# A change to a kernel

A Trainium2 kernel in raw Bass. Each change is traced through the code before it is run; then its result is given, and at the end why.

## The inputs

The reference program's inputs, by name, type and shape:

~~~text
x: float32 [2, 256, 512]
ctx_4096: float32 [2, 512, 512]
L0_attn_Wq: float32 [512, 4096]
L0_attn_bq: float32 [4096]
L0_attn_Wk: float32 [512, 4096]
L0_attn_bk: float32 [4096]
L0_attn_Wv: float32 [512, 4096]
L0_attn_bv: float32 [4096]
L0_attn_Wo: float32 [4096, 512]
L0_attn_bo: float32 [512]
L0_attn_gq: float32 [4096]
L0_attn_gk: float32 [4096]
L0_xattn_x1_scale: float32 [1]
L0_xattn_x1_zp: float32 [1]
L0_xattn_x2_scale: float32 [1]
L0_xattn_x2_zp: float32 [1]
L0_ffn_base_W: float32 [512, 512]
L0_ffn_base_b: float32 [512]
L0_ffn_router_W: float32 [15, 512]
L0_ffn_router_b: float32 [15]
L0_ffn_A: float32 [8, 16, 512]
L0_ffn_B: float32 [8, 512, 16]
L0_ffn_expert_map: int32 [15]
~~~

## The kernel

This version passes the check below. Parts that the changes do not touch are left out, as marked.

~~~python
from contextlib import ExitStack
import concourse.bass as bass
from concourse import mybir
F32 = mybir.dt.float32
F32R = mybir.dt.float32r
BF16 = mybir.dt.bfloat16
I32 = mybir.dt.int32
ALU = mybir.AluOpType
ACT = mybir.ActivationFunctionType
AX = mybir.AxisListType
P = 128
B, S, D = 2, 256, 512
T = B * S
NT = T // P
NC = D // P
SKV = 512
NH, DH = 32, 128
NP = NH // 2
NS = 2 * NH
PW = 2 * DH
INNER = NH * DH
NE, RK, NR = 8, 16, 15
RA = P + NR + 1
EPS_LN, EPS_RMS = 1e-5, 1e-6
ROUND = 12582912.0
WARM_UP = 10
MID = 128.0
QMIN, QMAX = 0.0, 255.0
assert QMIN == 0.0
U1 = 2 * NH
def decoder_layer(nc, x, ctx_t, wk, wq, wv, wo, bk, bq, bv, bo, gk, gq, qscal, ra_w, base_b, router_b, bm_w,
                  expert_map, out):
    st = ExitStack()
    with st:
        def sem(name):
            return st.enter_context(nc.semaphore(name))
        def bank(name, shape, dt=F32):
            return st.enter_context(nc.psum_tensor(name, shape, dt))
        base = (nc.sbuf_base + 63) // 64 * 64
        top = [base]
        def place(name, shape, dt, at=None):
            size = {F32: 4, F32R: 4, BF16: 2, I32: 4}[dt]
            for n in shape[1:]:
                size *= n
            if at is None:
                at = top[0]
                top[0] += (size + 31) // 32 * 32
            return nc.alloc_sbuf_tensor_at(name, shape, dt, offset=at), at
        def here(name, shape, dt, at=None):
            return place(name, shape, dt, at)[0]
# ... lines 51 to 53 left out
        q_all, q_at = place("q_all", [P, NH, T], F32)
# ... lines 55 to 71 left out
        ident_r = here("ident_r", [P, P], F32R)
# ... lines 73 to 91 left out
        qc = here("qc", [P, 8], F32)
        assert top[0] <= nc.sbuf_usable_end, (top[0], nc.sbuf_usable_end)
        half = NT * PW * 4
        acc_k = here("acc_k", [P, T], F32, vh_at + half)
        acc_q = here("acc_q", [P, T], F32, vh_at + half + 2048)
        rkb = here("rkb", [P, T], F32, vl_at + half)
        diag = here("diag", [P, NT, P], F32, vl_at + half + 2048)
        square = here("square", [P, 2, T], F32, pt_at)
        xin = here("xin", [P, NT, D], F32, q_at + (NH - NT) * T * 4)
        KS = T * 4
        ctx_f = here("ctx_f", [P, B * NC, SKV], F32, q_at)
        ctx_k = here("ctx_k", [P, B * NC, SKV], BF16, q_at + 8 * KS)
        xb = here("xb", [P, NT, D], F32, q_at + 12 * KS)
        xb_lo = here("xb_lo", [P, NT, D], F32R, q_at + 12 * KS)
        xb_hi = here("xb_hi", [P, NT, D], F32R, q_at + 16 * KS)
        bo_b = here("bo_b", [P, D], F32, q_at + 20 * KS)
        ctx_kept = nc.dram_tensor("ctx_kept", (P, B * NC, SKV), BF16, kind="Internal").ap()
        x_res = here("x_res", [P, NT, D], F32, k_at)
        rb_b = here("rb_b", [P, NR], F32, k_at + 12 * KS)
        em_i = here("em_i", [P, NR], I32, k_at + 12 * KS + 64)
        bb_b = here("bb_b", [P, D], F32, k_at + 14 * KS)
        wo_30_hi = here("wo_30_hi", [P, D], F32R, k_at + 5 * KS)
        wo_30_lo = here("wo_30_lo", [P, D], F32R, k_at + 6 * KS)
        k_31_hi = here("k_31_hi", [P, T], F32R, k_at + 7 * KS)
        k_31_lo = here("k_31_lo", [P, T], F32R, k_at + 8 * KS)
        q_31_hi = here("q_31_hi", [P, T], F32R, k_at + 9 * KS)
        q_31_lo = here("q_31_lo", [P, T], F32R, k_at + 10 * KS)
        bm_f = here("bm_f", [P, D], F32, k_at + 15 * KS)
        ra_f = here("ra_f", [P, NC * RA], F32, k_at + 16 * KS)
        ctx_q = here("ctx_q", [P, B * NC, SKV], BF16, k_at + 18 * KS)
        xn = here("xn", [P, NT, D], F32, q_at)
        q1t = here("q1t", [P, NT, NC, P], BF16, q_at + 6 * KS)
        corr_hi = here("corr_hi", [P, B, SKV], F32R, q_at + 8 * KS)
        corr_lo = here("corr_lo", [P, B, SKV], F32R, q_at + 4 * KS)
        hw = here("hw", [P, NT, P], F32, q_at + 10 * KS)
        ones_b = here("ones_b", [P, P], BF16, q_at + 11 * KS)
        small_at = q_at + 12 * KS
        emf = here("emf", [P, NR], F32, small_at)
        onehot = here("onehot", [P, NE, NR], F32, small_at + 128)
        logit = here("logit", [P, NT, NR], F32, small_at + 1024)
        pr = here("pr", [P, NT, NR], F32, small_at + 1536)
        top8 = here("top8", [P, NT, 8], F32, small_at + 2048)
        cut = here("cut", [P, NT, NR], F32, small_at + 2304)
        kept = here("kept", [P, NT, NR], F32, small_at + 2560)
        spread = here("spread", [P, NT, NE, NR], F32, small_at + 3072)
        gate = here("gate", [P, NT, NE], F32, small_at + 5120)
        fsm = here("fsm", [P, 3 * NT], F32, small_at + 5376)
        cs = here("cs", [P, NT], F32, small_at + 5888)
        cm = here("cm", [P, NT], F32, small_at + 5952)
        cb = here("cb", [P, NT], F32, small_at + 6016)
        x_bias = here("x_bias", [P, NT], F32, pt_at)
        rsd = here("rsd", [P, NT], F32, small_at + 5632)
        ra_hi = here("ra_hi", [P, NC * RA], F32R, q_at + 16 * KS)
        ra_lo = here("ra_lo", [P, NC * RA], F32R, q_at + 18 * KS)
        bm_hi = here("bm_hi", [P, D], F32R, q_at + 20 * KS)
        bm_lo = here("bm_lo", [P, D], F32R, q_at + 21 * KS)
        wo_last_hi = here("wo_last_hi", [P, D], F32R, q_at + 22 * KS)
        wo_last_lo = here("wo_last_lo", [P, D], F32R, q_at + 23 * KS)
        wo_last_f = here("wo_last_f", [P, D], F32, k_at + 4 * KS)
        o_last_hi = here("o_last_hi", [P, T], F32R, q_at + 24 * KS)
        o_last_lo = here("o_last_lo", [P, T], F32R, q_at + 25 * KS)
        hwt_hi = here("hwt_hi", [P, NT, P], F32R, qh_at)
        hwt_lo = here("hwt_lo", [P, NT, P], F32R, ql_at)
        acc = [bank(f"acc{t}", [P, D]) for t in range(NT)]
        p_v = bank("p_v", [P, 2, PW])
        p_s = bank("p_s", [P, 2, S])
        p_t = bank("p_t", [P, 2, S])
        p_o = bank("p_o", [P, T])
        p_flat = [p_v[:].rearrange("p a b -> p (a b)"), p_s[:].rearrange("p a b -> p (a b)"),
                  p_t[:].rearrange("p a b -> p (a b)"), p_o[:]]
# ... lines 162 to 174 left out
        w_hi_done = sem("w_hi_done")
        w_lo_dve = sem("w_lo_dve")
        w_lo_pool = sem("w_lo_pool")
# ... lines 178 to 208 left out
        ctx_kept_out = sem("ctx_kept_out")
        ctx_back = sem("ctx_back")
        ra_landed = sem("ra_landed")
        x_bo_landed = sem("x_bo_landed")
        bm_landed = sem("bm_landed")
        base_b_landed = sem("base_b_landed")
        router_b_landed = sem("router_b_landed")
        map_landed = sem("map_landed")
        wo_last_landed = sem("wo_last_landed")
        stored = sem("stored")
        ctx_step = sem("ctx_step")
        chain = sem("chain")
        xb_step = sem("xb_step")
        xb_lo_done = sem("xb_lo_done")
        xb_added = sem("xb_added")
        wo_last_hi_done = sem("wo_last_hi_done")
        wo_last_done = sem("wo_last_done")
        x1_ready = sem("x1_ready")
        ones_b_made = sem("ones_b_made")
        ctx_quantised = sem("ctx_quantised")
        col_sums_ready = sem("col_sums_ready")
        col_part_done = sem("col_part_done")
        var_ready = sem("var_ready")
        rstd_ready = sem("rstd_ready")
        coef_ready = sem("coef_ready")
        linear_done = sem("linear_done")
        q1_done = sem("q1_done")
        q1t_ready = sem("q1t_ready")
        q1t_out = sem("q1t_out")
        row_part_done = sem("row_part_done")
        product_ready = sem("product_ready")
        col_lo_done = sem("col_lo_done")
        col_part_added = sem("col_part_added")
        x1_kept = sem("x1_kept")
        row_sums_ready = sem("row_sums_ready")
        x2_done = sem("x2_done")
        x3_normed = sem("x3_normed")
        base_b_added = sem("base_b_added")
# ... lines 247 to 261 left out
        def last_halves():
            return [p_flat[NT - 1][:, 0:PW], acc[1][:, 0:PW]]
        def out_parts():
            whole = [(t, slice(0, D), p_flat[t]) for t in range(NT - 1)]
            return whole + [(NT - 1, slice(g * PW, (g + 1) * PW), half) for g, half in enumerate(last_halves())]
        def peeled(n, first, end):
            return isinstance(n, int) and first <= n < end
        def head(a, h):
            return a[:, bass.ds(h, 1), :].rearrange("p a t -> p (a t)")
        def column(a, h):
            return a[:, bass.ds(h, 1)]
        def parts(n):
            return [w[:, n, 0:NC * DH].rearrange("p (c n) -> p c n", c=NC) for w in (w_hi, w_lo)]
        def pair_parts(n):
            return [w[:, n, :].rearrange("p (c n) -> p c n", c=NC) for w in (w_hi, w_lo)]
        block = st.enter_context(nc.Block())
        @block.sync
        def _(sp):
# ... lines 280 to 285 left out
            def load_heads(w, i, before):
                for r in range(4):
                    sp.wait_ge(w_lo_dve, before + 4 * i + r - 3)
                    sp.dma_start(raw[:, r, :], w[bass.ds(4 * i + r, 1)].rearrange("a p n -> (a p) n")
                                 ).then_inc(w_landed[r], 16)
# ... lines 291 to 304 left out
            def load_wv(pair, c, n):
                sp.dma_start(raw[:, n, :], wv[bass.ds(2 * pair + c, 1)].rearrange("a p n -> (a p) n")
                             ).then_inc(w_landed[n], 16)
            def load_wo(h):
                sp.dma_start(raw[:, 1, :], wo[bass.ds(h, 1)].rearrange("a p n -> (a p) n")
                             ).then_inc(w_landed[1], 16)
            for n in range(4):
                sp.wait_ge(w_lo_dve, U1 - 3 + n if n < 2 else U1 + n - 1)
                load_wv(n // 2, n % 2, n % 2)
            def pair_loads(p):
                for j in range(3 if peeled(p, NP - 1, NP) else 4):
                    if peeled(p, 0, 1) and j < 2:
                        sp.wait_ge(w_lo_dve, U1 + 3 + j)
                    else:
                        sp.wait_ge(w_lo_pool, 4 * p + j - 1 + peeled(p, NP - 1, NP) * (j // 2))
                    if j % 2:
                        load_wo(2 * p + j // 2)
                    else:
                        load_wv(p + 2, j // 2, 0)
# ... lines 324 to 331 left out
            sp.dma_start(ra_f[:], ra_w).then_inc(ra_landed, 16)
            sp.dma_start(bm_f[:], bm_w).then_inc(bm_landed, 16)
            sp.dma_start(bb_b[:], base_b.partition_broadcast(P)).then_inc(base_b_landed, 16)
            sp.dma_start(rb_b[:], router_b.partition_broadcast(P)).then_inc(router_b_landed, 16)
            sp.dma_start(em_i[:], expert_map.partition_broadcast(P)).then_inc(map_landed, 16)
            pair_loads(11)
            sp.wait_ge(scores_ready, 2 * 22)
            sp.wait_ge(ctx_kept_out, 16)
            sp.dma_start(ctx_q[:], ctx_kept).then_inc(ctx_back, 16)
            for p in range(12, NP - 1):
                pair_loads(p)
            pair_loads(NP - 1)
            for n, (t, cols, y) in enumerate(out_parts()):
                sp.wait_ge(out_done, n + 1)
                sp.dma_start(out[t][:, cols], xn[:, t, cols]).then_inc(stored, 16)
            sp.wait_ge(stored, 16 * (NT + 1))
        def column_sums(pe, b):
            if b == 0:
                pe.wait_ge(ctx_back, 16)
                pe.wait_ge(ones_b_made, 1)
            for c in range(NC):
                mm = pe.matmul(p_flat[b], ones_b[:], ctx_q[:, b * NC + c, :], start=(c == 0), stop=(c == NC - 1))
            mm.then_inc(col_sums_ready, 1)
        def add_column_part(pe, t):
            if t % 2 == 0:
                pe.wait_ge(col_lo_done, t // 2 + 1)
            pe.wait_ge(linear_done, t + 1)
            pe.matmul(acc[t][:], ident_r[:], corr_hi[:, t // 2, :], start=False, stop=False, skip_group_check=True)
            pe.matmul(acc[t][:], ident_r[:], corr_lo[:, t // 2, :], start=False, stop=True, skip_group_check=True
                      ).then_inc(col_part_added, 1)
        def transpose_q1(pe, t):
            pe.wait_ge(q1_done, t + 1)
            if t >= 2:
                pe.wait_ge(q1t_out, t - 1)
            for c in range(NC):
                mm = pe.transpose(p_flat[2 + t % 2][:, c * P:(c + 1) * P], xn[:, t, c * P:(c + 1) * P], ident[:])
            mm.then_inc(q1t_ready, 1)
        def quant_product(pe, t):
            pe.wait_ge(q1t_out, t + 1)
            if t >= 2:
                pe.wait_ge(x2_done, t - 1)
            elif t == 1:
                pe.wait_ge(col_lo_done, 2)
            for c in range(NC):
                mm = pe.matmul(p_flat[t % 2], q1t[:, t, c, :], ctx_q[:, t // 2 * NC + c, :], start=(c == 0),
                               stop=(c == NC - 1))
            mm.then_inc(product_ready, 1)
        def row_sums(pe):
            for t in range(NT):
                for c in range(NC):
                    mm = pe.matmul(p_flat[3][:, t:t + 1], q1t[:, t, c, :], ones_b[:, 0:1],
                                   start=(c == 0), stop=(c == NC - 1))
            mm.then_inc(row_sums_ready, 1)
        def transpose_x3(pe, t):
            pe.wait_ge(x3_normed, t + 1)
            for c in range(NC):
                mm = pe.transpose(acc[t][:, c * P:(c + 1) * P], xn[:, t, c * P:(c + 1) * P], ident[:])
            mm.then_inc(x3t_ready, 1)
# ... lines 390 to 421 left out
        def _(pe):
# ... lines 423 to 425 left out
            for t in range(NT):
                pe.wait_ge(ln_done if t % 2 else ln_done_act, t // 2 + 1)
                for c in range(NC):
                    mm = pe.transpose(acc[t][:, c * P:(c + 1) * P], xin[:, t, c * P:(c + 1) * P], ident[:])
# ... lines 430 to 450 left out
            def project(i, r, before):
                u = before + 4 * i + r
                n = r % 2
                pe.wait_ge(w_lo_dve, u + 1)
                if not peeled(u, 0, 2):
                    pe.wait_ge(squared, u - 1)
                hi, lo = parts(n)
                for c in range(NC):
                    pe.matmul(p_flat[2 + n], hi[:, c, :], xnt_hi[:, c, :], start=(c == 0), stop=False)
                    pe.matmul(p_flat[2 + n], lo[:, c, :], xnt_hi[:, c, :], start=False, stop=False)
                    mm = pe.matmul(p_flat[2 + n], hi[:, c, :], xnt_lo[:, c, :], start=False, stop=(c == NC - 1))
                mm.then_inc(proj_ready, 1)
            def sum_squares(sums, dst, n):
                pe.wait_ge(summed, n)
                for t in range(NT):
                    mm = pe.matmul(dst[:, t:t + 1], sums[:, t * P:(t + 1) * P], ones[:, 0:1],
                                   start=True, stop=True)
                mm.then_inc(ssq_ready, 1)
# ... lines 469 to 510 left out
            def transpose_probs(s, b):
                pe.wait_ge(p_normed, s + 1)
                for m in range(2):
                    for a in range(2):
                        mm = pe.transpose(p_t[:, m, a * P:(a + 1) * P],
                                          probs[:, b, a, m * P:(m + 1) * P], ident[:])
                mm.then_inc(pt_ready, 1)
# ... lines 518 to 532 left out
            def project_out(h, b):
                if b == 0:
                    pe.wait_ge(o_lo_done, h + 1)
                    pe.wait_ge(w_lo_pool, 2 * h + 2)
                for t in (2 * b, 2 * b + 1):
                    tt = slice(t * P, (t + 1) * P)
                    pe.matmul(acc[t][:], o_hi[:, tt], wo_hi[:], start=False, stop=False, skip_group_check=True)
                    pe.matmul(acc[t][:], o_lo[:, tt], wo_hi[:], start=False, stop=False, skip_group_check=True)
                    mm = pe.matmul(acc[t][:], o_hi[:, tt], wo_lo[:], start=False, stop=False,
                                   skip_group_check=True)
                if b == 1:
                    mm.then_inc(wo_used, 1)
            def project_last(n):
# ... lines 546 to 552 left out
                for t in (2 * b, 2 * b + 1):
# ... lines 554 to 557 left out
                    if w == 1:
                        mm.then_inc(x1_ready, 1)
            def probs_v(s, within, b, par, half):
                pe.wait_ge(pt_lo_done, s + 1)
                for m in range(2):
                    cols = slice(within * DH, (within + 1) * DH)
                    vh, vl = v_hi[:, par, 2 * b + m, cols], v_lo[:, par, 2 * b + m, cols]
                    dst = p_o[:, half * S:(half + 1) * S]
                    pe.matmul(dst, vh, pt_hi[:, m, :], start=(m == 0), stop=False)
                    pe.matmul(dst, vl, pt_hi[:, m, :], start=False, stop=False)
                    mm = pe.matmul(dst, vh, pt_lo[:, m, :], start=False, stop=(m == 1))
                mm.then_inc(pv_done, 1)
            def pair(p, par, first=False):
                for j in range(4):
                    b = j % 2
                    h = 2 * p + j // 2
                    s = 2 * h + b
                    scores(h + b, 1 - b)
                    transpose_probs(s, b)
                    if first:
                        v_tile(p + 1, j, 1 - par, w_lo_dve, U1 + 4)
                    elif peeled(s, NS - 5, NS - 4):
                        v_tile(p + 1, j, 1 - par, w_lo_pool, 4 * p - 1, range(0, NC - 1))
                    else:
                        v_tile(p + 1, j, 1 - par, w_lo_pool, 4 * p - 1)
                    if not (first and j < 2):
                        project_out(h - 1, b)
                    if j == 0:
                        pe.wait_ge(v_lo_done, 2 * p + 2)
                    probs_v(s, j // 2, b, par, b)
            def last_pair():
                for j in range(4):
                    s = NS - 4 + j
                    if j < 3:
                        scores(NH - 2 + (j + 1) % 2, (j + 1) // 2, s + 1)
                    transpose_probs(s, j % 2)
                    if j == 0:
                        v_tile(NP - 1, 3, 1, w_lo_pool, 0, range(NC - 1, NC))
                    if j == 3:
                        column_sums(pe, 0)
                    if j < 2:
                        project_out(NH - 3, j)
                    if j > 0:
                        project_last(j - 1)
                    if j == 0:
                        pe.wait_ge(v_lo_done, NH - 1)
                    if j == 2:
                        pe.wait_ge(v_lo_done, NH)
                    probs_v(s, j % 2, j // 2, 1, j % 2)
                column_sums(pe, 1)
                project_last(3)
# ... lines 609 to 660 left out
        def _(act):
            def weights_hi(i, r, before, landed):
                u = before + 4 * i + r
                act.wait_ge(w_landed[r], 16 * (landed + i + 1))
                if not peeled(u, 0, 2):
                    act.wait_ge(proj_ready, u - 1)
                act.copy(w_hi[:, r % 2, 0:NC * DH], raw[:, r, :]).then_inc(w_hi_done, 1)
# ... lines 668 to 683 left out
            def normalise_x(t):
                act.wait_ge(ln_shift, t // 2 + 1)
                act.activation(xin[:, t, :], xin[:, t, :], ACT.Identity, scale=rstd[:, t:t + 1],
                               bias=x_bias[:, t:t + 1]).then_inc(ln_done_act, 1)
# ... lines 688 to 716 left out
            def pair_weights_hi(n, buf, half_, landed):
                act.wait_ge(w_landed[n], 16 * (NH // 2 + landed))
                act.copy(w_hi[:, buf, half_ * 512:(half_ + 1) * 512], raw[:, n, :]).then_inc(w_hi_done, 1)
            def split_k_hi(h):
                act.copy(k_hi[:], head(k_all, h)).then_inc(kq_hi, 1)
            def split_q_hi(h):
                act.copy(q_hi[:], head(q_all, h)).then_inc(kq_hi, 1)
            def v_half_hi(pair, e, par):
                act.wait_ge(v_ready, 2 * pair + e + 1)
                act.copy(v_hi[:, par, 2 * e:2 * e + 2, :], p_v[:]).then_inc(v_hi_done, 1)
            def exps(s, b, n):
                act.wait_ge(nb_done, s + 1)
                for a in range(2):
                    act.activation(probs[:, n, a, :], p_s[:, a, :], ACT.Exp, bias=nbias[:, n, a:a + 1],
                                   scale=rq_t[:, 2 * b + a:2 * b + a + 1], accum_out=rsum[:, n, a:a + 1]
                                   ).then_inc(exp_done, 1)
            act.wait_ge(k_normed, 1)
            split_k_hi(0)
            act.wait_ge(squared, NH + 1)
            split_q_hi(0)
            act.wait_ge(proj_ready, U1 - 1)
            pair_weights_hi(0, 0, 0, 1)
            pair_weights_hi(1, 0, 1, 1)
            take(NH // 4 - 1, 2, NH, q_all, bq_c)
            take(NH // 4 - 1, 3, NH, q_all, bq_c)
            pair_weights_hi(0, 1, 0, 2)
            v_half_hi(0, 0, 0)
            pair_weights_hi(1, 1, 1, 2)
            exps(0, 0, 0)
            v_half_hi(0, 1, 0)
            def column_part(b):
                act.wait_ge(col_sums_ready, b + 1)
                act.activation(corr_hi[:, b, :], p_flat[b], ACT.Copy, scale=qc[:, 3:4]
                               ).then_inc(col_part_done, 1)
            def last_out_hi(n):
                act.wait_ge(pv_done, NS - 3 + n)
                cols = slice(n // 2 * S, (n // 2 + 1) * S)
                h = NH - 2 + n % 2
                act.activation((o_hi, o_last_hi)[n % 2][:, cols], p_o[:, n % 2 * S:(n % 2 + 1) * S], ACT.Identity,
                               bias=bv_c[:, h:h + 1]).then_inc(o_hi_done, 1)
            def head_out_hi(h):
                act.wait_ge(pv_done, 2 * h)
                act.activation(o_hi[:], p_o[:], ACT.Identity, bias=column(bv_c, h - 1)).then_inc(o_hi_done, 1)
            def late_hi(n):
                if n == 0:
                    act.wait_ge(wo_last_landed, 16)
                    act.copy(wo_last_hi[:], wo_last_f[:]).then_inc(wo_last_hi_done, 1)
                elif n == 1:
                    act.wait_ge(ra_landed, 16)
                    act.copy(ra_hi[:], ra_f[:]).then_inc(rab_hi_done, 1)
                elif n == 2:
                    act.wait_ge(bm_landed, 16)
                    act.copy(bm_hi[:], bm_f[:]).then_inc(rab_hi_done, 1)
                elif n == 3:
                    act.copy(k_31_hi[:], k_all[:, NH - 1, :]).then_inc(kq_31_hi, 1)
                else:
                    act.copy(q_31_hi[:], q_all[:, NH - 1, :]).then_inc(kq_31_hi, 1)
            def probs_hi(s):
                act.wait_ge(pt_ready, s + 1)
                act.copy(pt_hi[:], p_t[:]).then_inc(pt_hi_done, 1)
            def pair(p, par):
                for j in range(4):
                    b = j % 2
                    h = 2 * p + j // 2
                    s = 2 * h + b
                    if b == 0 and not peeled(h, 0, 1):
                        head_out_hi(h)
                    if b == 0:
                        act.wait_ge(scores_ready, 2 * h + 2)
                        split_k_hi(h + 1)
                        if not peeled(s, 0, 1):
                            split_q_hi(h + 1)
                    probs_hi(s)
                    if peeled(s, 0, 1):
                        split_q_hi(1)
                    exps(s + 1, 1 - b, 1 - b)
                    if b == 1:
                        if not peeled(s, NS - 5, NS - 4):
                            v_half_hi(p + 1, j // 2, 1 - par)
                        act.wait_ge(w_landed[1], 16 * (NH // 2 + 3 + 2 * p + j // 2))
                        if not peeled(h, 0, 1):
                            act.wait_ge(wo_used, h)
                        act.copy(wo_hi[:], raw[:, 1, :]).then_inc(w_hi_done, 1)
                    else:
                        pair_weights_hi(0, par, j // 2, 3 + 2 * p + j // 2)
                    if b == 1 and peeled(s, 47, 56):
                        late_hi((s - 47) // 2)
            def last_pair():
                p = NP - 1
                for j in range(4):
                    s = NS - 4 + j
                    if j == 0:
                        head_out_hi(NH - 2)
                    else:
                        last_out_hi(j - 1)
                    probs_hi(s)
                    if j < 3:
                        exps(s + 1, (j + 1) // 2, (j + 1) % 2)
                    if j == 0:
                        act.wait_ge(w_landed[1], 16 * (NH // 2 + 3 + 2 * p))
                        act.copy(wo_30_hi[:], raw[:, 1, :]).then_inc(w_hi_done, 1)
                        v_half_hi(NP - 1, 1, 1)
                        pair_weights_hi(0, 1, 0, 3 + 2 * p)
                    elif j == 2:
                        pair_weights_hi(0, 1, 1, 4 + 2 * p)
                column_part(0)
                last_out_hi(3)
# ... lines 824 to 830 left out
            def linear(t):
                act.wait_ge(coef_ready, t // 2 + 1)
                act.activation(xn[:, t, :], acc[t][:], ACT.Relu, scale=cs[:, t:t + 1], bias=cb[:, t:t + 1]
                               ).then_inc(linear_done, 1)
            def keep_x1(t):
                act.wait_ge(col_part_added, t + 1)
                act.copy(x_res[:, t, :], acc[t][:]).then_inc(x1_kept, 1)
            def q1_out(t):
                act.wait_ge(q1t_ready, t + 1)
                act.activation(q1t[:, t, :, :].rearrange("p c n -> p (c n)"), p_flat[2 + t % 2], ACT.Identity,
                               bias=qc[:, 7:8]).then_inc(q1t_out, 1)
            def normalise(t):
                act.wait_ge(coef_ready, 3 + t)
                act.activation(xn[:, t, :], x_res[:, t, :], ACT.Identity, scale=rstd[:, t:t + 1],
                               bias=cb[:, t:t + 1]).then_inc(x3_normed, 1)
            def x3_hi(t):
                act.wait_ge(x3t_ready, t + 1)
                act.copy(xnt_hi[:, :, t * P:(t + 1) * P], acc[t][:].rearrange("p (c n) -> p c n", c=NC)
                         ).then_inc(x3_hi_done, 1)
# ... lines 850 to 872 left out
            act.wait_ge(hwt_ready, 1)
            act.copy(hwt_hi[:].rearrange("p t n -> p (t n)"), acc[0][:]).then_inc(hwt_hi_done, 1)
        @block.gpsimd
        def _(pool):
# ... lines 877 to 889 left out
            def add_square(i, r, before, sums):
                u = before + 4 * i + r
                pool.wait_ge(squared, u + 1)
                if not peeled(u, 0, 1):
                    pool.wait_ge(summed, u)
                pool.tensor_tensor(sums[:], sums[:], square[:, r % 2, :], ALU.add).then_inc(summed, 1)
            for r in range(4):
                add_square(0, r, 0, acc_k)
# ... lines 898 to 907 left out
            def chunk_lo(dst, hi, slot, n):
                pool.wait_ge(w_hi_done, U1 + n + 1)
                pool.tensor_tensor(dst, raw[:, slot, :], hi, ALU.subtract).then_inc(w_lo_pool, 1)
            def pair_chunk_lo(buf, half_, slot, n):
                cols = slice(half_ * 512, (half_ + 1) * 512)
                chunk_lo(w_lo[:, buf, cols], w_hi[:, buf, cols], slot, n)
            def split_kq_lo(h):
                pool.wait_ge(kq_hi, 2 * h + 1)
                pool.tensor_tensor(k_lo[:], head(k_all, h), k_hi[:], ALU.subtract).then_inc(kq_lo, 1)
                pool.wait_ge(kq_hi, 2 * h + 2)
                pool.tensor_tensor(q_lo[:], head(q_all, h), q_hi[:], ALU.subtract).then_inc(kq_lo, 1)
            pool.wait_ge(ssq_out, 2)
            pool.tensor_tensor(rq_t[:], ssq[:], mhalf[:], ALU.pow).then_inc(rms_done, 1)
            def mark_experts():
                pool.wait_ge(map_landed, 16)
                pool.tensor_copy(emf[:], em_i[:]).then_inc(made, 1)
                pool.wait_ge(made, 6)
                for e in range(NE):
                    ins = pool.tensor_scalar(onehot[:, e, :], emf[:], float(e), None, ALU.is_equal)
                ins.then_inc(experts_marked, 1)
            def pair(p, par):
                for j in range(4):
                    h = 2 * p + j // 2
                    if j % 2 == 0:
                        split_kq_lo(h + 1)
                        pair_chunk_lo(par, j // 2, 0, 4 + 4 * p + j)
                    else:
                        chunk_lo(wo_lo[:], wo_hi[:], 1, 4 + 4 * p + j)
                    if peeled(p, NP - 5, NP - 4) and j == 0:
                        pool.memset(ones_b[:], 1.0).then_inc(ones_b_made, 1)
            def last_pair():
                n = 4 + 4 * (NP - 1)
                chunk_lo(wo_30_lo[:], wo_30_hi[:], 1, n)
                pair_chunk_lo(1, 0, 0, n + 1)
                pair_chunk_lo(1, 1, 0, n + 2)
            pair(0, 0)
            with pool.Fori(0, (NP - 6) // 2) as i:
                pair(2 * i + 1, 1)
                pair(2 * i + 2, 0)
            for p in range(NP - 5, NP - 1):
                pair(p, p % 2)
            last_pair()
            for g in range(2):
                pool.wait_ge(var_ready, g + 1)
                pool.tensor_tensor(rstd[:, 2 * g:2 * g + 2], vare[:, 2 * g:2 * g + 2], mhalf[:, 0:2], ALU.pow
                                   ).then_inc(rstd_ready, 1)
            mark_experts()
            for t in range(NT):
                pool.wait_ge(var_ready, 3 + t)
# ... lines 957 to 959 left out
            for t in range(NT):
                pool.tensor_tensor(x_res[:, t, :], x_res[:, t, :], bb_b[:], ALU.add).then_inc(base_b_added, 1)
        @block.vector
        def _(dve):
            links = 0
            def link(ins):
                nonlocal links
                links += 1
                ins.then_inc(chain, 1)
                dve.wait_ge(chain, links)
            def later(ins):
                nonlocal links
                links += 1
                ins.then_inc(chain, 1)
                return links
            def done(n):
                dve.wait_ge(chain, n)
            def x_stats(t):
                dve.wait_ge(x_landed[t], 16)
                return later(dve.bn_stats(stats[:, t, :], xin[:, t, :]))
            def aggregate(t, n):
                done(n)
                return later(dve.bn_aggr(mv[:, t, :], stats[:, t, :]))
            def x_variance(t, n):
                done(n)
                dve.tensor_scalar(vare[:, t:t + 1], mv[:, t, 1:2], EPS_LN, None, ALU.add).then_inc(ln_var, 1)
            def x_shift(t):
                dve.wait_ge(ln_rstd, t + 1)
                dve.scalar_tensor_tensor(out=x_bias[:, t:t + 1], in0=mv[:, t, 0:1], scalar=-1.0,
                                         in1=rstd[:, t:t + 1], op0=ALU.mult, op1=ALU.mult).then_inc(ln_shift, 1)
            def normalise_x(t):
                dve.wait_ge(ln_rstd, t + 1)
                dve.tensor_scalar(xin[:, t, :], xin[:, t, :], mv[:, t, 0:1], rstd[:, t:t + 1],
                                  ALU.subtract, ALU.mult).then_inc(ln_done, 1)
            st0 = x_stats(0)
            st1 = x_stats(1)
# ... lines 996 to 1008 left out
            dve.wait_ge(xt_ready, 1)
            dve.tensor_copy(xnt_hi[:, :, 0:P], acc[0][:].rearrange("p (c n) -> p c n", c=NC)).then_inc(xt_hi_0, 1)
            normalise_x(3)
            def weights_lo(i, r, before):
                dve.wait_ge(w_hi_done, before + 4 * i + r + 1)
                n = r % 2
                dve.tensor_tensor(w_lo[:, n, 0:NC * DH], raw[:, r, :], w_hi[:, n, 0:NC * DH], ALU.subtract
                                  ).then_inc(w_lo_dve, 1)
            def norm_k(i, r):
                h = 4 * i + r
                dve.scalar_tensor_tensor(out=head(k_all, h), in0=head(k_all, h), scalar=column(g_c, h),
                                         in1=rkb[:], op0=ALU.mult, op1=ALU.mult).then_inc(k_normed, 1)
            weights_lo(0, 0, 0)
            for t in range(NT):
                dve.wait_ge(xt_hi if t else xt_hi_0, max(t, 1))
                tt = slice(t * P, (t + 1) * P)
                dve.tensor_tensor(xnt_lo[:, :, tt], acc[t][:].rearrange("p (c n) -> p c n", c=NC),
                                  xnt_hi[:, :, tt], ALU.subtract).then_inc(xt_lo, 1)
            for r in range(1, 4):
                weights_lo(0, r, 0)
# ... lines 1029 to 1031 left out
            def quant_constants():
                dve.wait_ge(qs_landed, 16)
                dve.reciprocal(qc[:, 0:1], qs_b[:, 0:1])
                dve.reciprocal(qc[:, 1:2], qs_b[:, 2:3])
                dve.tensor_tensor(qc[:, 2:3], qs_b[:, 0:1], qs_b[:, 2:3], ALU.mult)
                dve.tensor_scalar(qc[:, 7:8], qs_b[:, 0:1], 0.0, -(ROUND + MID), ALU.mult, ALU.add)
                dve.tensor_scalar(qc[:, 3:4], qs_b[:, 1:2], -1.0, MID, ALU.mult, ALU.add)
                link(dve.tensor_scalar(qc[:, 4:5], qs_b[:, 3:4], -1.0, MID, ALU.mult, ALU.add))
                link(dve.tensor_tensor(qc[:, 3:4], qc[:, 3:4], qc[:, 2:3], ALU.mult))
                dve.tensor_tensor(qc[:, 5:6], qc[:, 4:5], qc[:, 2:3], ALU.mult)
                link(dve.scalar_tensor_tensor(out=qc[:, 6:7], in0=qc[:, 4:5], scalar=float(D), in1=qc[:, 3:4],
                                              op0=ALU.mult, op1=ALU.mult))
            def quantise_ctx(g, step):
                n = slice(2 * g, 2 * g + 2)
                c = ctx_f[:, n, :]
                if step == 0:
                    dve.wait_ge(ctx_landed[g], 16)
                    dve.tensor_scalar(c, c, qc[:, 1:2], qs_b[:, 3:4], ALU.mult, ALU.add).then_inc(ctx_step, 1)
                elif step == 1:
                    dve.wait_ge(ctx_step, 2 * g + 1)
# ... lines 1052 to 1056 left out
            def split_x(t, step):
                if step == 0:
                    dve.wait_ge(x_bo_landed, 16 * (NT + 1))
                    dve.tensor_tensor(xb[:, t, :], xb[:, t, :], bo_b[:], ALU.add).then_inc(xb_step, 1)
                elif step == 1:
                    dve.wait_ge(xb_step, 2 * t + 1)
                    dve.tensor_copy(xb_hi[:, t, :], xb[:, t, :]).then_inc(xb_step, 1)
                else:
                    dve.wait_ge(xb_step, 2 * t + 2)
                    dve.tensor_tensor(xb_lo[:, t, :], xb[:, t, :], xb_hi[:, t, :], ALU.subtract
                                      ).then_inc(xb_lo_done, 1)
# ... lines 1068 to 1078 left out
            def mean_squares(src, n):
                dve.wait_ge(ssq_ready, n)
                dve.tensor_scalar(ssq[:], src[:, 0:NT], 1.0 / INNER, EPS_RMS, ALU.mult, ALU.add
                                  ).then_inc(ssq_out, 1)
# ... lines 1083 to 1087 left out
            for t in range(NT):
                dve.tensor_scalar(diag[:, t, :], ident[:], rk_t[:, t:t + 1], None, ALU.mult).then_inc(diag_made, 1)
            weights_lo(1, 0, NH)
            dve.wait_ge(rkb_ready, 1)
# ... lines 1092 to 1099 left out
            def slot_max(s, b, n):
                dve.wait_ge(scores_ready, s + 1)
                dve.tensor_reduce(nmax[:, n, :], p_s[:], AX.X, ALU.max, negate=True).then_inc(max_done, 1)
                dve.wait_ge(max_done, s + 1)
                dve.tensor_tensor(nbias[:, n, :], nmax[:, n, :], rq_t[:, 2 * b:2 * b + 2], ALU.mult
                                  ).then_inc(nb_done, 1)
            def slot_norm(s, n):
                dve.wait_ge(exp_done, 2 * s + 2)
                dve.reciprocal(rinv[:, n, :], rsum[:, n, :]).then_inc(rinv_done, 1)
                dve.wait_ge(rinv_done, s + 1)
                dve.tensor_scalar(probs[:, n, 0, :], probs[:, n, 0, :], rinv[:, n, 0:1], None, ALU.mult)
                dve.tensor_scalar(probs[:, n, 1, :], probs[:, n, 1, :], rinv[:, n, 1:2], None, ALU.mult
                                  ).then_inc(p_normed, 1)
            def v_half_lo(pair, e, par):
                dve.wait_ge(v_hi_done, 2 * pair + e + 1)
                dve.tensor_tensor(v_lo[:, par, 2 * e:2 * e + 2, :], p_v[:], v_hi[:, par, 2 * e:2 * e + 2, :],
                                  ALU.subtract).then_inc(v_lo_done, 1)
            def out_lo(h):
                dve.wait_ge(o_hi_done, h + 1)
                dve.scalar_tensor_tensor(out=o_lo[:], in0=p_o[:], scalar=column(bv_c, h), in1=o_hi[:],
                                         op0=ALU.add, op1=ALU.subtract).then_inc(o_lo_done, 1)
            def first_pairs_lo(n):
                dve.wait_ge(w_hi_done, U1 + n + 1)
                cols = slice(n % 2 * 512, n % 2 * 512 + 512)
                dve.tensor_tensor(w_lo[:, n // 2, cols], raw[:, n % 2, :], w_hi[:, n // 2, cols], ALU.subtract
                                  ).then_inc(w_lo_dve, 1)
            first_pairs_lo(0)
            first_pairs_lo(1)
            dve.wait_ge(kq_hi, 2)
            dve.tensor_tensor(k_lo[:], k_all[:, 0, :], k_hi[:], ALU.subtract).then_inc(kq_lo, 1)
            dve.tensor_tensor(q_lo[:], q_all[:, 0, :], q_hi[:], ALU.subtract).then_inc(kq_lo, 1)
            first_pairs_lo(2)
            v_half_lo(0, 0, 0)
# ... lines 1133 to 1138 left out
            def last_out_lo(n):
                dve.wait_ge(o_hi_done, NH - 1 + n)
                cols = slice(n // 2 * S, (n // 2 + 1) * S)
                h = NH - 2 + n % 2
                dve.scalar_tensor_tensor(out=(o_lo, o_last_lo)[n % 2][:, cols], in0=p_o[:, n % 2 * S:(n % 2 + 1) * S],
                                         scalar=bv_c[:, h:h + 1], in1=(o_hi, o_last_hi)[n % 2][:, cols],
                                         op0=ALU.add, op1=ALU.subtract).then_inc(o_lo_done, 1)
            def late_lo(n):
                if n == 0:
# ... lines 1148 to 1150 left out
                elif n == 1:
                    dve.wait_ge(rab_hi_done, 1)
                    dve.tensor_tensor(ra_lo[:], ra_f[:], ra_hi[:], ALU.subtract).then_inc(rab_lo_done, 1)
                elif n == 2:
                    dve.wait_ge(rab_hi_done, 2)
                    dve.tensor_tensor(bm_lo[:], bm_f[:], bm_hi[:], ALU.subtract).then_inc(rab_lo_done, 1)
                elif n == 3:
                    dve.wait_ge(kq_31_hi, 1)
                    dve.tensor_tensor(k_31_lo[:], k_all[:, NH - 1, :], k_31_hi[:], ALU.subtract).then_inc(kq_31_lo, 1)
                else:
                    dve.wait_ge(kq_31_hi, 2)
                    dve.tensor_tensor(q_31_lo[:], q_all[:, NH - 1, :], q_31_hi[:], ALU.subtract).then_inc(kq_31_lo, 1)
            def probs_lo(s):
                dve.wait_ge(pt_hi_done, s + 1)
                dve.tensor_tensor(pt_lo[:], p_t[:], pt_hi[:], ALU.subtract).then_inc(pt_lo_done, 1)
            def pair(p, par):
                for j in range(4):
                    b = j % 2
                    h = 2 * p + j // 2
                    s = 2 * h + b
                    if b == 0 and not peeled(h, 0, 1):
                        out_lo(h - 1)
                    slot_max(s + 1, 1 - b, 1 - b)
                    probs_lo(s)
                    slot_norm(s + 1, 1 - b)
                    if b == 1 and not peeled(s, NS - 5, NS - 4):
                        v_half_lo(p + 1, j // 2, 1 - par)
                    if b == 1 and peeled(s, 49, 58):
                        late_lo((s - 49) // 2)
# ... lines 1180 to 1185 left out
            def stats1(t):
                dve.wait_ge(x1_ready, t + 1)
                return later(dve.bn_stats(stats[:, t, :], acc[t][:]))
            def pair_variance(g, n):
                t0 = 2 * g
                done(n)
                later(dve.bn_aggr(mv[:, t0, :], stats[:, t0, :]))
                done(later(dve.bn_aggr(mv[:, t0 + 1, :], stats[:, t0 + 1, :])))
                dve.tensor_scalar(vare[:, t0:t0 + 2], mv[:, t0:t0 + 2, 1], EPS_LN, None, ALU.add
                                  ).then_inc(var_ready, 1)
            def pair_coefficients(g):
                a = slice(2 * g, 2 * g + 2)
                dve.wait_ge(rstd_ready, g + 1)
                link(dve.tensor_scalar(cs[:, a], rstd[:, a], qc[:, 0:1], None, ALU.mult))
                link(dve.tensor_tensor(cm[:, a], mv[:, a, 0], cs[:, a], ALU.mult))
                dve.tensor_scalar(cb[:, a], cm[:, a], -1.0, qs_b[:, 1:2], ALU.mult, ALU.add).then_inc(coef_ready, 1)
            def quantise(t):
                dve.wait_ge(linear_done, t + 1)
                dve.tensor_scalar(xn[:, t, :], xn[:, t, :], QMAX, ROUND, ALU.min, ALU.add).then_inc(q1_done, 1)
            def second_sum(t):
                dve.wait_ge(x1_kept, t + 1)
                dve.wait_ge(product_ready, t + 1)
                dve.scalar_tensor_tensor(out=x_res[:, t, :], in0=p_flat[t % 2], scalar=qc[:, 2:3],
                                         in1=x_res[:, t, :], op0=ALU.mult, op1=ALU.add).then_inc(x2_done, 1)
            def column_lo(b):
                dve.wait_ge(col_part_done, b + 1)
                dve.scalar_tensor_tensor(out=corr_lo[:, b, :], in0=p_flat[b], scalar=qc[:, 3:4],
                                         in1=corr_hi[:, b, :], op0=ALU.mult, op1=ALU.subtract
                                         ).then_inc(col_lo_done, 1)
            def row_part():
                dve.wait_ge(row_sums_ready, 1)
                dve.tensor_scalar(rsd[:], p_flat[3][:, 0:NT], qc[:, 5:6], qc[:, 6:7], ALU.mult, ALU.add
                                  ).then_inc(row_part_done, 1)
            def stats3(t):
                dve.wait_ge(x2_done, t + 1)
                return later(dve.bn_stats(stats[:, t, :], x_res[:, t, :]))
            def variance3(t, n):
                done(n)
                link(dve.bn_aggr(mv[:, t, :], stats[:, t, :]))
                dve.tensor_scalar(vare[:, t:t + 1], mv[:, t, 1:2], EPS_LN, None, ALU.add).then_inc(var_ready, 1)
            def bias3(t):
                dve.wait_ge(rstd_ready, 3 + t)
                dve.scalar_tensor_tensor(out=cb[:, t:t + 1], in0=mv[:, t, 0:1], scalar=-1.0,
                                         in1=rstd[:, t:t + 1], op0=ALU.mult, op1=ALU.mult).then_inc(coef_ready, 1)
            def x3_lo(t):
                dve.wait_ge(x3_hi_done, t + 1)
                tt = slice(t * P, (t + 1) * P)
                dve.tensor_tensor(xnt_lo[:, :, tt], acc[t][:].rearrange("p (c n) -> p c n", c=NC),
                                  xnt_hi[:, :, tt], ALU.subtract).then_inc(x3_lo_done, 1)
            out_lo(NH - 3)
            slot_max(NS - 3, 0, 1)
# ... lines 1237 to 1290 left out
            def wide(a):
                return a.unsqueeze(2).to_broadcast([P, NT, NR])
            link(dve.tensor_reduce(fsm[:, 0:NT], logit[:], AX.X, ALU.max))
            dve.tensor_tensor(logit[:], logit[:], wide(fsm[:, 0:NT]), ALU.subtract).then_inc(max_taken, 1)
            dve.wait_ge(router_exp_done, 1)
            link(dve.tensor_reduce(fsm[:, NT:2 * NT], pr[:], AX.X, ALU.add))
# ... lines 1297 to 1320 left out
            dve.tensor_tensor(hwt_lo[:].rearrange("p t n -> p (t n)"), acc[0][:],
                              hwt_hi[:].rearrange("p t n -> p (t n)"), ALU.subtract).then_inc(hwt_lo_done, 1)
            for n, (t, cols, y) in enumerate(out_parts()):
                dve.wait_ge(base_b_added, t + 1)
                dve.wait_ge(y_ready, n + 1)
                dve.scalar_tensor_tensor(out=xn[:, t, cols], in0=y, scalar=rsd[:, t:t + 1],
                                         in1=x_res[:, t, cols], op0=ALU.add, op1=ALU.add).then_inc(out_done, 1)
def kernel(**inputs):
    import numpy as np
# ... lines 1330 to 1332 left out
    def per_head(w):
        return np.ascontiguousarray(w.reshape(NC, P, NH, DH).transpose(2, 1, 0, 3)).reshape(NH, P, NC * DH)
    def per_pair(w):
        n = w.shape[1] // PW
        t = w.reshape(2, 2, P, n, PW).transpose(3, 0, 2, 1, 4)
        return np.ascontiguousarray(t).reshape(2 * n, P, 2 * PW)
    def columns(v):
        return np.ascontiguousarray(v.reshape(NH, DH).T)
# ... lines 1341 to 1365 left out
    args = [nc.dram_tensor(k, v.shape, mybir.dt.from_np(v.dtype), kind="ExternalInput").ap()
            for k, v in arrays.items()]
    y = nc.dram_tensor("out_y", (NT, P, D), F32, kind="ExternalOutput").ap()
# ... lines 1369 to 1372 left out
~~~

## The check

Each version is built for the chip and then run in the instruction-level simulator with its race detector on. The run must end, and the outputs must be finite and agree with the reference within bounds. A version can fail by a data race, a semaphore race, a deadlock, NaN or inf, wrong values, a read of memory that it has not written, or a refusal by the build. The simulator fills memory that was never written with NaN and refuses most reads of bytes that still belong to an earlier tile.

## Change 1, to the kernel above

~~~diff
--- before.py
+++ after.py
@@ -121,10 +121,12 @@
         ctx_q = here("ctx_q", [P, B * NC, SKV], BF16, k_at + 18 * KS)
         xn = here("xn", [P, NT, D], F32, q_at)
         q1t = here("q1t", [P, NT, NC, P], BF16, q_at + 6 * KS)
-        corr_hi = here("corr_hi", [P, B, SKV], F32R, q_at + 8 * KS)
-        corr_lo = here("corr_lo", [P, B, SKV], F32R, q_at + 4 * KS)
+        ctx_sum = here("ctx_sum", [P, B, SKV], F32R, q_at + 8 * KS)
+        corr = here("corr", [P, B, SKV], F32R, q_at + 4 * KS)
         hw = here("hw", [P, NT, P], F32, q_at + 10 * KS)
         ones_b = here("ones_b", [P, P], BF16, q_at + 11 * KS)
+        ones_r = here("ones_r", [P, P], F32R, q_at + 11 * KS + 512)
+        two_rows = here("two_rows", [P, P], F32R, q_at + 11 * KS + 1024)
         small_at = q_at + 12 * KS
         emf = here("emf", [P, NR], F32, small_at)
         onehot = here("onehot", [P, NE, NR], F32, small_at + 128)
@@ -225,6 +227,8 @@
         wo_last_done = sem("wo_last_done")
         x1_ready = sem("x1_ready")
         ones_b_made = sem("ones_b_made")
+        rows_cleared = sem("rows_cleared")
+        ctx_summed = sem("ctx_summed")
         ctx_quantised = sem("ctx_quantised")
         col_sums_ready = sem("col_sums_ready")
         col_part_done = sem("col_part_done")
@@ -347,17 +351,14 @@
             sp.wait_ge(stored, 16 * (NT + 1))
         def column_sums(pe, b):
             if b == 0:
-                pe.wait_ge(ctx_back, 16)
-                pe.wait_ge(ones_b_made, 1)
-            for c in range(NC):
-                mm = pe.matmul(p_flat[b], ones_b[:], ctx_q[:, b * NC + c, :], start=(c == 0), stop=(c == NC - 1))
-            mm.then_inc(col_sums_ready, 1)
+                pe.wait_ge(ones_b_made, 4)
+            pe.wait_ge(ctx_summed, (NC - 1) * (b + 1))
+            pe.matmul(p_flat[b], ones_r[:], ctx_sum[:, b, :], start=True, stop=True).then_inc(col_sums_ready, 1)
         def add_column_part(pe, t):
             if t % 2 == 0:
                 pe.wait_ge(col_lo_done, t // 2 + 1)
             pe.wait_ge(linear_done, t + 1)
-            pe.matmul(acc[t][:], ident_r[:], corr_hi[:, t // 2, :], start=False, stop=False, skip_group_check=True)
-            pe.matmul(acc[t][:], ident_r[:], corr_lo[:, t // 2, :], start=False, stop=True, skip_group_check=True
+            pe.matmul(acc[t][:], two_rows[:], corr[:, t // 2, :], start=False, stop=True, skip_group_check=True
                       ).then_inc(col_part_added, 1)
         def transpose_q1(pe, t):
             pe.wait_ge(q1_done, t + 1)
@@ -746,7 +747,7 @@
             v_half_hi(0, 1, 0)
             def column_part(b):
                 act.wait_ge(col_sums_ready, b + 1)
-                act.activation(corr_hi[:, b, :], p_flat[b], ACT.Copy, scale=qc[:, 3:4]
+                act.activation(corr[:, b, :], p_flat[b], ACT.Copy, scale=qc[:, 3:4]
                                ).then_inc(col_part_done, 1)
             def last_out_hi(n):
                 act.wait_ge(pv_done, NS - 3 + n)
@@ -925,6 +926,14 @@
                 for e in range(NE):
                     ins = pool.tensor_scalar(onehot[:, e, :], emf[:], float(e), None, ALU.is_equal)
                 ins.then_inc(experts_marked, 1)
+            def add_ctx(b, c):
+                if c == 1:
+                    pool.wait_ge(ctx_back, 16)
+                    first = ctx_q[:, b * NC, :]
+                else:
+                    pool.wait_ge(ctx_summed, (NC - 1) * b + c - 1)
+                    first = ctx_sum[:, b, :]
+                pool.tensor_tensor(ctx_sum[:, b, :], first, ctx_q[:, b * NC + c, :], ALU.add).then_inc(ctx_summed, 1)
             def pair(p, par):
                 for j in range(4):
                     h = 2 * p + j // 2
@@ -935,6 +944,13 @@
                         chunk_lo(wo_lo[:], wo_hi[:], 1, 4 + 4 * p + j)
                     if peeled(p, NP - 5, NP - 4) and j == 0:
                         pool.memset(ones_b[:], 1.0).then_inc(ones_b_made, 1)
+                        pool.memset(ones_r[:].bitcast(F32), 1.0).then_inc(ones_b_made, 1)
+                        pool.memset(two_rows[:].bitcast(F32), 0.0).then_inc(rows_cleared, 1)
+                        pool.wait_ge(rows_cleared, 1)
+                        pool.memset(two_rows[0:1, :].bitcast(F32), 1.0).then_inc(ones_b_made, 1)
+                        pool.memset(two_rows[P // 2:P // 2 + 1, :].bitcast(F32), 1.0).then_inc(ones_b_made, 1)
+                    if peeled(p, NP - 3, NP - 1) and j > 0:
+                        add_ctx(p - (NP - 3), j)
             def last_pair():
                 n = 4 + 4 * (NP - 1)
                 chunk_lo(wo_30_lo[:], wo_30_hi[:], 1, n)
@@ -1209,8 +1225,9 @@
                                          in1=x_res[:, t, :], op0=ALU.mult, op1=ALU.add).then_inc(x2_done, 1)
             def column_lo(b):
                 dve.wait_ge(col_part_done, b + 1)
-                dve.scalar_tensor_tensor(out=corr_lo[:, b, :], in0=p_flat[b], scalar=qc[:, 3:4],
-                                         in1=corr_hi[:, b, :], op0=ALU.mult, op1=ALU.subtract
+                half = slice(P // 2, P)
+                dve.scalar_tensor_tensor(out=corr[half, b, :], in0=p_flat[b][half], scalar=qc[half, 3:4],
+                                         in1=corr[half, b, :], op0=ALU.mult, op1=ALU.subtract
                                          ).then_inc(col_lo_done, 1)
             def row_part():
                 dve.wait_ge(row_sums_ready, 1)
~~~

### Trace

**Step 1. The hunks.**
- Buffers: `ctx_sum` takes `corr_hi`'s place (q_at+8·KS), `corr` takes `corr_lo`'s (q_at+4·KS). `ones_r` and `two_rows` are new F32R [128,128] tensors at 11·KS+512 and +1024.
- Semaphores: `rows_cleared` and `ctx_summed` are added.
- `column_sums`: one F32R matmul into `p_flat[b]`; waits on `ones_b_made` 4 and `ctx_summed` 3(b+1); the `ctx_back` wait leaves PE.
- `add_column_part`: one matmul of `two_rows` with `corr` into `acc[t]`.
- `column_part`: ScalarE writes `corr[:, b, :]`.
- `add_ctx`: GpSimd sums four chunks of `ctx_q` into `ctx_sum`.
- Pool `pair`: four more memsets at p=11, j=0; `add_ctx` at p=13, 14, j=1..3.
- `column_lo`: VectorE rewrites partitions 64..127 of `corr` in place.

**Step 2. Addresses.** KS = T·4 = 2048 B, one head of `q_all`. `ctx_sum` is 2·512·4 = 4096 B, heads 8 and 9, ending where `hw` starts at 10·KS. `corr` covers heads 4 and 5, after `xn` (8192 B, heads 0 to 3) and before `q1t` at 6·KS. Within head 11, `ones_b` uses bytes 0..255, `ones_r` 512..1023 and `two_rows` 1024..1535, all below `small_at`. The new tensors overlap no live neighbour and `top[0]` does not move.

**Step 3. Is head 11 of `q_all` still read when the memsets land at p=11, j=0?** The readers are `split_q_hi(11)` on ScalarE and `split_kq_lo(11)` on GpSimd (pair 5, j=0). Just before the memsets, `split_kq_lo(23)` waits for `kq_hi >= 48`, so ScalarE's copy of head 11 (increment 24) has completed.

The GpSimd read needs a chain, since the Trainium skill, "GPSIMD Engine Reference", states that consecutive Pool instructions are no barrier between the cores. `split_k_hi(23)` follows `act.wait_ge(scores_ready, 46)`. The `kq_lo` wait in `scores` is left out. Another chain is this: `chunk_lo` instructions issued after that read raise `w_lo_pool`, `v_tile` waits on it, and its `v_ready` gates ScalarE before `kq_hi` 48. In addition, each core writes only the partitions it read itself.

**Step 4. Are heads 8 and 9 free for `ctx_sum` at p=13?** The reads of these heads are in pairs 3 and 4, earlier still, so step 3's chain covers them. The early aliases `ctx_k` (8·KS to 12·KS) are read by the store that raises `ctx_kept_out`. SP runs `sp.wait_ge(ctx_kept_out, 16)` before it issues the reload, and `add_ctx(0, 1)` waits for `ctx_back`. That store also precedes the filling of `q_all` over the same bytes.

**Step 5. `ones_b_made`.** There are four increments: `ones_b`, `ones_r`, row 0, row 64. The only printed wait is `>= 4`, which all four increments must meet, so their order is irrelevant. `row_sums` reads `ones_b[:, 0:1]` and `add_column_part` reads `two_rows` after `column_sums(pe, 0)` on PE, behind that wait. The whole-tile clear is ordered before the two row writes by `pool.wait_ge(rows_cleared, 1)`. The row writes start at partitions 0 and 64 and are disjoint.

**Step 6. `add_ctx` by hand.** `peeled(p, 13, 15)` gives p=13 → b=0 and p=14 → b=1, both in the Python loop `range(11, 15)`.
- (0,1): waits `ctx_back` 16; chunks 0+1; `ctx_summed` becomes 1.
- (0,2): waits 1; adds chunk 2; becomes 2.
- (0,3): waits 2; adds chunk 3; becomes 3.
- (1,1): chunks 4+5; becomes 4.
- (1,2): waits 3+2−1 = 4; adds chunk 6; becomes 5.
- (1,3): waits 5; adds chunk 7; becomes 6.

Can different increments meet PE's wait for 3? (1,1) has no `ctx_summed` wait on (0,3), so increments 3 and 4 are separated by `chunk_lo` of (13,3)... corrected: `chunk_lo` of (13,3) precedes (0,3); between (0,3) and (1,1) lie `split_kq_lo(29)` and two chunk subtractions. By that same page each core starts the next instruction after finishing its own share, and completion needs all eight cores. So (0,3) completes before (1,1). PE's wait for 6 equals the total.

**Step 7. Can the new `ctx_back` wait on GpSimd close a cycle?** SP issues the reload after `pair_loads(11)` and `scores_ready >= 44`. `pair_loads(11)` needs `w_lo_pool` up to 44+3−1 = 46. At (13,1) GpSimd has issued chunks through n = 4+52+1 = 57, so 54 increments. Scores 44 belong to heads near 22, which GpSimd split at pair 10 or 11. The reload depends on nothing after p=13. PE needs `ctx_summed` only in `last_pair`, and GpSimd's pair 14 waits on `w_hi_done` and `kq_hi` from ScalarE's pair 14, which do not need PE's `last_pair`.

**Step 8. The removed wait.** `quant_product` reads `ctx_q` on PE and relied on `pe.wait_ge(ctx_back, 16)`. The order now runs `ctx_back` → `add_ctx(0,1)` → `ctx_summed >= 3` → PE's `column_sums(pe, 0)`, which comes before the products. The DMA's completion is carried through that chain.

**Step 9. Accesses to `corr`.** ScalarE writes all 128 partitions and raises `col_part_done`. VectorE waits for b+1, then reads and writes partitions 64..127 exactly in place. Its read of `p_flat[b]` follows ScalarE's by the same wait, so the bank is not shared in time. PE waits `col_lo_done >= t//2+1` at t=0 and t=2. All operands, including the scalar `qc[half, 3:4]`, start at partition 64, and only one tensor input is in PSUM. `quant_product` at t=1 still waits `col_lo_done` 2.

**Step 10. Values.** `ones_r.T @ ctx_sum` gives every partition the sum over 128 partitions of four chunks, the same column sum as before. `corr` holds hi on partitions 0..63 and sum·scale − hi on 64..127. `two_rows` as the stationary operand has rows 0 and 64 all ones, so out[m,n] = corr[0,n] + corr[64,n] = hi + lo. The other rows multiply finite, written values by zero.

Is `ctx_sum` exact in F32R? The quantising lines are left out. `QMAX` and `MID` bound the entries at 255 in magnitude, so the sums are integers of at most 1020, ten bits. The Trainium skill does not say how wide the F32R mantissa is; a format that kept only bf16's 8 bits would round sums above 256, and centred sums mostly stay below that.

**Step 11. Legality.** GpSimd touches SBUF only. The passing `chunk_lo` writes F32R from GpSimd; new are BF16+BF16→F32R and F32R+BF16→F32R, on the elementwise path that computes in fp32. The memsets write the F32R tensors through `.bitcast(F32)`, 4 bytes for 4 and aligned, and a matmul then reads them as F32R. The values 0.0 and 1.0 are exact. The Trainium skill does not say whether the build demands an F32R-typed producer, and the making of `ident_r` is left out. This stays open as a possible refusal.

**Step 12. Forecast.** No race, cycle or unwritten read follows from the printed lines. The open risks are a build refusal over the bitcast memsets or the mixed dtypes, then rounding of `ctx_sum`. The riskiest new access is PE's read of `ctx_sum`, and through it of `ctx_q`, closed by `pe.wait_ge(ctx_summed, (NC - 1) * (b + 1))`. A pass is the likeliest outcome, with a refusal next.

Verdict before the run: it passes the check (chance of passing: 62 in 100).

### Result

The version failed with a data race.

~~~text
RaceCondition: Serialization hazard (Pool instruction with Q7 core 0 writing SBUF partitions 64-79 then Pool instruction with Q7 core 4 writing SBUF partitions 64-79): the earlier instruction is Pool instruction #177 and engine Pool is only synchronized with Pool instructions through #175 when the current instruction issues; two Q7 cores both reading, or both writing, the same 16 SBUF partitions at the same time can corrupt data and hang the Pool engine (seen on trn2 hardware). Make the Pool engine wait for the earlier instruction's completion before it issues the current one.
Earlier instruction:
I-3509 :  PL Memset out=[dt.float32@two_rows_123_set+8192:[[128, 1], [1, 128]]] mode=Const constant=1065353216  update:S[ones_b_made]++1
Current instruction:
I-3511 :  PL TensorTensor wait:S[w_hi_done]>=114 out=[dt.float32r@wo_lo_64_set:[[512, 128], [1, 512]]] in=[dt.float32@raw_65_set+512:[[2048, 128], [1, 512]], dt.float32r@wo_hi_63_set:[[512, 128], [1, 512]]] op=AluOpType.subtract  update:S[w_lo_pool]++1
~~~

## Trying a fix

The earlier instruction, I-3509, is the memset of 1.0 over `two_rows[P // 2:P // 2 + 1, :]`. Q7 cores are counted from the operand's start partition, so core 0 serves the slice at partition 64. The current one, I-3511, is the `wo_lo` subtract: `w_hi_done` 114 = 64 + n + 1 gives n = 49, pair 11, j = 1. It starts at partition 0, so core 4 serves 64-79. GpSimd is synchronized only through #175, which fits the clear behind `rows_cleared`; no Pool wait covers #177. The added row-64 memset set this off. A repair must hold later Pool work until that memset completes. A wait for the existing total of `ones_b_made`, placed right behind it, also covers the row-0 write; the other Pool accesses added start at partition 0.

~~~diff
--- before.py
+++ after.py
@@ -950,4 +950,5 @@
                         pool.memset(two_rows[0:1, :].bitcast(F32), 1.0).then_inc(ones_b_made, 1)
                         pool.memset(two_rows[P // 2:P // 2 + 1, :].bitcast(F32), 1.0).then_inc(ones_b_made, 1)
+                        pool.wait_ge(ones_b_made, 4)
                     if peeled(p, NP - 3, NP - 1) and j > 0:
                         add_ctx(p - (NP - 3), j)
~~~

All four increments of `ones_b_made` come from memsets issued before the new wait, so it cannot deadlock, and no later instruction issues before the row-64 write completes. The clear was already waited for, which covers the shift from core 4 to core 0 in the other direction. Remaining risks are faults hidden until now: F32R rounding of `ctx_sum`, the in-place half write of `corr`, or a left-out user of the new bytes. None shows in the printed lines. Chance of passing: 85 in 100.

The patched version passed the check.

The run confirms that a Pool wait behind the row-64 memset removes the reported hazard, and the check found no second fault; the patched version was not run on a chip. The patch cures the fault. It gives up the overlap of the two row memsets with the Pool work that follows. The sentence "A repair must hold later Pool work until that memset completes" is too strict: VectorE could write row 64 instead, behind a wait on `rows_cleared`, since its instructions use no Q7 core. That was not tried.

## Why change 1 failed

The rule comes from the message: two Q7 cores must not both write, or both read, the same 16 SBUF partitions at once, whatever the tensor. The Trainium skill, "GPSIMD Engine Reference", states that consecutive Pool instructions are no barrier between cores. In the passing kernel the `ones_b` memset precedes the same `chunk_lo`, but both span 128 partitions, so each group keeps one core.

The trace in hindsight. Step 5 closed the memsets with "The row writes start at partitions 0 and 64 and are disjoint." It compared bytes of `two_rows` only, and no step visited the Pool instruction after the last memset. Step 3's "each core writes only the partitions it read itself" holds for the full-height memsets, which start at partition 0. It is false for the memset of row 64, where core 0 writes a partition that core 4 read in `split_kq_lo(11)`. Those two are still ordered, because the wait on `rows_cleared` needs every core to have finished the clear and its earlier Pool work. The printed code shows no Pool wait on `ones_b_made`, only PE's. Step 12's "No race" was therefore false.

The refusal and rounding risks of steps 10 and 11 are in the patched version unchanged and did not fail the check.

To carry over. When a change brings together GpSimd compute instructions that start at different partitions, check whether two different cores both write, or both read, the same 16 partitions, even in different tensors. If they do, look for a Pool wait between the two that needs the earlier one to have completed.
